# A change to a kernel

A Trainium2 kernel in raw Bass. Each change is traced through the code before it is run; then its result is given, and at the end why.

## The inputs

The reference program's inputs, by name, type and shape:

~~~text
x: float32 [4, 256, 128]
ctx_1024: float32 [4, 1601, 128]
L0_xattn_Wq: float32 [128, 128]
L0_xattn_bq: float32 [128]
L0_xattn_Wk: float32 [128, 128]
L0_xattn_bk: float32 [128]
L0_xattn_Wv: float32 [128, 128]
L0_xattn_bv: float32 [128]
L0_xattn_Wo: float32 [128, 128]
L0_xattn_bo: float32 [128]
L0_ffn_Wr: float32 [8, 128]
L0_ffn_W1: float32 [8, 128, 512]
L0_ffn_b1: float32 [8, 512]
L0_ffn_Wo: float32 [512, 128]
L0_ffn_bo: float32 [128]
L0_ffn_gamma: float32 [128]
L0_ffn_beta: float32 [128]
~~~

## The kernel

This version passes the check below. Parts that the changes do not touch are left out, as marked.

~~~python
from contextlib import ExitStack
import numpy as np
import concourse.bass as bass
from concourse import mybir
F32 = mybir.dt.float32
BF16 = mybir.dt.bfloat16
I32 = mybir.dt.int32
ALU = mybir.AluOpType
ACT = mybir.ActivationFunctionType
AX = mybir.AxisListType
P = 128
B, L, D = 4, 256, 128
NK = 1601
H, DH = 16, 8
TOPK = NK // 2
NI, NE = 512, 8
KC = 13
KR = NK - (KC - 1) * P
QT = L // P
G = 2 * QT
NG = B * H * QT // G
NT = B * H * QT
RING = 3
HR = 8
VD = DH + 1
PART = DH * 3
NSEG = 8
SEG = NK // NSEG
NV = 24
AIM = 8
LEAN = 0.2
SHIFT = 1.0
# ... lines 33 to 47 stand in the diff
        def sem(name):
            return es.enter_context(nc.semaphore(name))
        k_parts = nc.dram_tensor("k_parts", [B * H * PART, NK], BF16).ap()
        q_parts = [nc.dram_tensor(f"q_parts{g}", [B * H * PART, L], BF16).ap() for g in range(3)]
        tops = nc.dram_tensor("tops", [NG, P, G * 2], BF16).ap()
        SN, PN = RING * G * NK, KC * L
        arena = sb("arena", [P, SN + 2 * PN])
        S = arena[:, 0:SN]
        PT = [arena[:, SN + i * PN:SN + (i + 1) * PN].rearrange("p (c q) -> p c q", c=KC) for i in range(2)]
        y = [sb(f"y{i}", [P, NK]) for i in range(2)]
        drop = [sb(f"drop{i}", [P, NK], BF16) for i in range(G)]
        signs = sb("signs", [P, G, NK], mybir.dt.int8)
        kst_flat = sb("kst", [P, HR * NK], BF16)
# ... lines 61 to 66 stand in the diff
        hit = sb("hit", [P, G, NV - 1])
        pick = sb("pick", [P, 2 * G, NV - 1])
        sums = sb("sums", [P, 2 * G])
# ... lines 70 to 74 left out
        bad = sb("bad", [P, G])
        bad2 = sb("bad2", [P, G])
        badf = sb("badf", [1, 1])
        badi = sb("badi", [1, G + 1], I32)
        mx = sb("mx", [P, 2, G])
        shift = sb("shift", [P, NT])
        unit = sb("unit", [P, NT])
        nunit = sb("nunit", [P, NT])
        base = sb("base", [P, NT])
        trial = sb("trial", [P, NT])
        thr = sb("thr", [P, NT])
        nmax = sb("nmax", [P, NT])
        sgn = [sb(f"sgn{i}", [P, NT]) for i in range(2)]
# ... lines 88 to 94 left out
        lo, hi, mid, cnt, keep, w0, w1, w2 = (sb(n, [P, 1]) for n in ("lo", "hi", "mid", "cnt", "keep", "w0", "w1", "w2"))
# ... lines 96 to 98 left out
        ranks = sb("ranks", [P, NV - 1])
        firsts = sb("firsts", [P, NE])
        ones = sb("ones", [P, 1])
# ... lines 102 to 108 stand in the diff
        used = [0]
        def carve(n, dt=F32):
            a = arena[:, used[0]:used[0] + n]
            used[0] += n
            if dt == BF16:
                a = a.bitcast(BF16)
            return a
        wq, wk, wv, bvb, blocks = (carve(D) for _ in range(5))
        cT = [carve(NK) for _ in range(2)]
        cx = [carve(KC * (D + 1)).rearrange("p (c d) -> p c d", c=KC) for _ in range(2)]
        xin = [carve(QT * D).rearrange("p (t d) -> p t d", t=QT) for _ in range(2)]
        kf = [carve(NK) for _ in range(2)]
        kp = [[carve(NK // 2 + 1, BF16)[:, 0:NK] for _ in range(3)] for _ in range(2)]
        qf = [carve(L) for _ in range(2)]
        qp = [[carve(L // 2, BF16) for _ in range(3)] for _ in range(2)]
        kres = carve(NK)
        qres = carve(L)
        xn = carve(QT * D).rearrange("p (t d) -> p t d", t=QT)
        xnT = carve(L)
        gram = carve(D + 1)
        t1 = carve(D)
        krow = carve(D)
        nkrow = carve(D)
        cov = carve(D)
        mb = carve(H)
# ... lines 134 to 138 left out
        stats = carve(QT * 6).rearrange("p (t s) -> p t s", t=QT)
        agg = carve(QT * 2).rearrange("p (t s) -> p t s", t=QT)
        rstd = carve(QT)
        assert used[0] <= SN + 2 * PN
        T = QT * P
        def carve_from(slot):
            used[0] = slot * G * NK
        def each(n, m=B):
            return [carve(n) for _ in range(m)]
# ... lines 148 to 151 left out
        ecn, ecnT, x1, xn2, xnT2 = (each(T, 3) for _ in range(5))
# ... lines 153 to 155 left out
        b1s = carve(NI)
# ... lines 157 to 160 left out
        wfs = carve(NI // P * D).rearrange("p (c d) -> p c d", c=NI // P)
        hT = [carve(NI * QT).rearrange("p (c q) -> p c q", c=NI // P) for _ in range(2)]
        assert used[0] <= G * NK
# ... lines 164 to 169 stand in the diff
            return (V_all[:, e, c * P:c * P + P] if c < 3 else
                    V_all[:, NE + e // 3, e % 3 * P:e % 3 * P + P])
# ... lines 172 to 179 left out
        s_const = sem("s_const")
# ... lines 181 to 215 left out
        s_ev = sem("s_ev")
# ... lines 217 to 221 left out
        s_badc = sem("s_badc")
        s_bad = sem("s_bad")
        s_sel = sem("s_sel")
        s_msk = sem("s_msk")
        s_x = sem("s_x")
        s_exp = sem("s_exp")
# ... lines 228 to 234 stand in the diff
        s_epk = sem("s_epk")
        s_epb = sem("s_epb")
# ... lines 237 to 256 left out
        s_ads = sem("s_ads")
        s_st2 = sem("s_st2")
        s_sd2 = sem("s_sd2")
# ... lines 260 to 270 stand in the diff
            return ps[:, CHAIN[b], 0:T]
        def ps_up(b, c):
            return ps[:, UP[b] + c // 2, c % 2 * T:c % 2 * T + T]
        ps_down = ps[:, 7, 0:T]
        ps_mask = ps[:, 2, 0:T]
        def S_at(g, k, a=0, n=NK):
            at = (g % RING * G + k) * NK + a
            return S[:, at:at + n]
        def S_dyn(g, k):
            return S[:, bass.ds(k * NK + g % RING * G * NK, NK)]
# ... lines 281 to 288 left out
        def _(sp):
            def column(vec):
                return vec.rearrange("(p a) -> p a", a=1)
            full = (KC - 1) * P
            def stacked(n):
                if n >= HR:
                    sp.wait_ge(s_x, XN * (n - HR + 1))
# ... lines 296 to 298 left out
                for g in range(3):
                    at = slice(PART * g, PART * (g + 1))
                    sp.dma_start(kst[at, n % HR, :], k_parts[rows, :]).then_inc(s_stk, 16)
                    sp.dma_start(qst[at, n % HR, :], q_parts[g][rows, :]).then_inc(s_stk, 16)
# ... lines 303 to 313 left out
            def inputs(b):
# ... lines 315 to 319 left out
                sp.dma_start(xin[i], x[b * L:b * L + L, :].rearrange("(t p) d -> p t d", p=P)).then_inc(s_pin[i], 16)
                sp.dma_start(cx[i][:, 0:KC - 1, 0:D],
                             ctx[b * NK:b * NK + full, :].rearrange("(c p) d -> p c d", p=P)).then_inc(s_pin[i], 16)
                sp.dma_start(cx[i][0:KR, KC - 1, 0:D], ctx[b * NK + full:(b + 1) * NK, :]).then_inc(s_pin[i], 16)
# ... lines 324 to 326 left out
            for dst, src in ((ident[:], ident_in), (wq, WqT), (bkc[:], column(bk)),
                             (bvb, bv.rearrange("(a d) -> a d", a=1).broadcast_to([P, D]))):
                sp.dma_start(dst, src).then_inc(s_w, 16)
# ... lines 330 to 339 stand in the diff
                    sp.wait_ge(s_pout[b % 2], 12 * 16)
                if b == 2:
# ... lines 342 to 345 left out
                for g in range(3):
                    dst = q_parts[g][rows, :].rearrange("(r j) q -> r j q", j=3)
                    for j in range(3):
                        sp.dma_start(dst[:, j, :], qp[b % 2][g]).then_inc(s_pout[b % 2], 16)
# ... lines 350 to 352 left out
                dst = k_parts[rows, :].rearrange("(r j) k -> r j k", j=3)
                for j in range(3):
                    sp.dma_start(dst[:, j, :], kp[b % 2][j]).then_inc(s_pout[b % 2], 16)
            for i in range(2):
# ... lines 357 to 363 stand in the diff
                        sp.dma_start(V_all[:, NE + e // 3, 0:n * P].rearrange("p (e n) -> p e n", e=n),
                                     W1[e:e + n, :, 3 * P:].rearrange("e d n -> d e n")).then_inc(s_ew, 16)
                if s == NG:
                    sp.wait_ge(s_msk, G * (NG - RING + 1))
                    for b in range(B):
                        sp.dma_start(xb[b].rearrange("p (n d) -> p n d", n=QT),
                                     x[b * T:b * T + T, :].rearrange("(n p) d -> p n d", p=P)).then_inc(s_ex, 16)
# ... lines 371 to 376 stand in the diff
            for s in range(NG + 4):
                on = stages(s)
                if on[1]:
                    highest(s - 1)
                if on[5]:
# ... lines 382 to 385 left out
            for b in range(B):
                sp.wait_ge(s_fin, b + 1)
                sp.dma_start(out[b * T:b * T + T, :].rearrange("(n p) d -> p n d", p=P),
                             ey[b].rearrange("p (n d) -> p n d", n=QT)).then_inc(s_out, 16)
            sp.wait_ge(s_out, 16 * B)
        @block.gpsimd
        def _(pool):
            for i in range(2):
                pool.memset(cx[i][:, :, D:D + 1], 1.0)
            pool.memset(ones[:], 1.0)
# ... lines 396 to 399 left out
            pool.memset(V_all[:].rearrange("p c (a d) -> p (c a) d", d=VD)[:, :, DH:VD], 1.0)
# ... lines 401 to 422 left out
            def first_step(g, h):
                pool.wait_ge(s_cnt[0], G * g + (h + 1) * QT)
                for j in range(QT):
                    t = g * G + h * QT + j
                    pool.tensor_scalar(trial[:, col(t)], sgn[0][:, col(t)], nunit[:, col(t)], base[:, col(t)],
                                       ALU.mult, ALU.add).then_inc(s_thr[1], 1)
# ... lines 429 to 436 left out
            def second_step(g, h):
# ... lines 438 to 446 left out
                for j in range(QT):
                    t = g * G + h * QT + j
                    pool.tensor_scalar(trial[:, col(t)], f_u[:, col(j)], gain[:, col(j)], trial[:, col(t)],
                                       ALU.mult, ALU.add).then_inc(s_thr[2], 1)
# ... lines 451 to 455 left out
            def third_step(g, h):
# ... lines 457 to 469 left out
                for j in range(QT):
                    t = g * G + h * QT + j
                    pool.tensor_scalar(trial[:, col(t)], f_u[:, col(j)], gain[:, col(j)], goal[:, col(h * QT + j)],
                                       ALU.mult, ALU.add).then_inc(s_thr[3], 1)
            def settle(g):
# ... lines 475 to 507 left out
                pool.tensor_scalar(bad[:], bad[:], -LOST, LOST, ALU.mult, ALU.add)
                pool.drain()
                pool.tensor_tensor(bad[:], bad[:], nxt, ALU.add).then_inc(s_badr, 1)
            pool.wait_ge(s_st0, B)
            for s in range(NG + 4):
                on = stages(s)
                if on[1]:
# ... lines 515 to 518 left out
                if s == NG:
                    pool.wait_ge(s_ex, 16 * B)
                    for h in range(B):
                        pool.tensor_tensor(xb[h].rearrange("p (n d) -> p n d", n=QT),
                                           xb[h].rearrange("p (n d) -> p n d", n=QT),
                                           bob[:].unsqueeze(1).broadcast_to([P, QT, D]), ALU.add).then_inc(s_exb, 1)
                if on[1]:
# ... lines 526 to 530 left out
                if on[2]:
                    settle(s - 2)
# ... lines 533 to 545 stand in the diff
            act.wait_ge(s_w, 16 * NW)
            for b in range(B + 1):
# ... lines 548 to 550 left out
                if b > 0:
                    act.wait_ge(s_kr, b)
                    act.activation(kp[(b - 1) % 2][1], kres, ACT.Copy).then_inc(s_k1, 1)
                if b < B:
# ... lines 555 to 558 left out
                    act.activation(kf[b % 2], psf[:, 0:NK], ACT.Identity, bias=bkc[:])
                    act.activation(kp[b % 2][0], psf[:, 0:NK], ACT.Identity, bias=bkc[:]).then_inc(s_kc, 1)
# ... lines 561 to 563 left out
                if b < B:
                    act.wait_ge(s_pxt, b + 1)
                    act.activation(xnT, ps[:, 6, 0:L], ACT.Copy).then_inc(s_pxc, 1)
            act.wait_ge(s_st0, B)
            def count(g, r, k):
                t = g * G + k
                if r == 0:
                    if k == 0 and g >= 1:
                        act.wait_ge(s_cnt[3], G * g)
                    act.wait_ge(s_ev, t + 1)
                else:
                    act.wait_ge(s_thr[r], t + 1)
                act.activation(signs[:, k, :], S_at(g, k), ACT.Sign, bias=trial[:, col(t)], scale=-1.0,
                               accum_out=sgn[r % 2][:, col(t)]).then_inc(s_cnt[r], 1)
            def weights(g, i):
# ... lines 579 to 589 stand in the diff
            def deviation(h):
                act.wait_ge(s_st1, h + 1)
                act.activation(estd[h], eag[h][:, :, 1], ACT.Sqrt, bias=eps5[:]).then_inc(s_sd1, 1)
            def normed_T(h):
                act.wait_ge(s_xt, h + 1)
                act.activation(xnT2[h], ps_chain(h), ACT.Copy).then_inc(s_xc, 1)
            def choice_T(h):
                act.wait_ge(s_ot, h + 1)
                act.activation(oneT_b[h], ps_chain(h)[0:NE, :], ACT.Copy)
                act.activation(oneT[h], ps_chain(h)[0:NE, :], ACT.Copy).then_inc(s_oc, 1)
# ... lines 600 to 606 left out
            def early_parts(s, k):
                for b in range(B - 1):
                    if (s, k) == (NG, 1):
                        heads_back(b)
                    if (s, k) == (NG, 2):
                        deviation(b)
                    if (s, k) == (NG, 3):
                        normed_T(b)
                    if (s, k) == (NG + 1, 0):
                        choice_T(b)
                if (s, k) == (NG + 3, 0):
# ... lines 618 to 634 stand in the diff
            normed_T(3)
            choice_T(3)
# ... lines 637 to 640 left out
        def _(pe):
            pe.wait_ge(s_w, 16 * NW)
            def values(b, first, last, done):
                if first == 0:
# ... lines 645 to 649 left out
                for c in range(first, last):
                    m = P if c < KC - 1 else KR
                    mm = pe.matmul(ps[0:m, 4 + (c - first) // 4, (c - first) % 4 * D:(c - first) % 4 * D + D],
                                   cT[b % 2][:, c * P:c * P + m], wv, start=True, stop=True)
                mm.then_inc(done, 1)
            def keys(b, first):
                if b > 0:
                    pe.wait_ge(s_kc, b)
                for c in range(first, first + 2):
                    n = min(512, NK - 512 * c)
                    mm = pe.matmul(ps[:, c, 0:n], wk, cT[b % 2][:, 512 * c:512 * c + n], start=True, stop=True)
                if first == 2:
                    mm.then_inc(s_k, 1)
            def moments_by_k(b):
# ... lines 664 to 666 left out
                pe.matmul(ps[:, 7, 2 * D:2 * D + 1], wk, gram[:, D:D + 1], start=True, stop=True).then_inc(s_mk2, 1)
            def covariance(b):
                pe.wait_ge(s_mk2c, b + 1)
                pe.matmul(ps[:, 7, 0:D], wk, t1, start=True, stop=False)
                pe.matmul(ps[:, 7, 0:D], krow[0:1, :], nkrow[0:1, :], start=False, stop=True).then_inc(s_cv, 1)
            def spread(b):
                pe.wait_ge(s_cvc, b + 1)
                pe.wait_ge(s_qp, b + 1)
                pe.matmul(ps[:, 6, 0:L], cov, qf[b % 2], start=True, stop=True).then_inc(s_z, 1)
            def variance(b):
                pe.wait_ge(s_zc, b + 1)
                for t in range(QT):
                    q = slice(t * P, t * P + P)
                    pe.matmul(ps[:, 7, t * 32:t * 32 + H], zq[:, q], heads1[:], start=True, stop=True)
                    mm = pe.matmul(ps[:, 7, t * 32 + H:t * 32 + 2 * H], qf[b % 2][:, q], mb, start=True, stop=True)
                mm.then_inc(s_vm, 1)
            def queries(b):
                pe.wait_ge(s_pxn, b + 1)
                for t in range(QT):
                    mm = pe.transpose(ps[:, 6, t * P:t * P + P], xn[:, t, :], ident[:])
                mm.then_inc(s_pxt, 1)
# ... lines 688 to 691 left out
                for c in range(KC):
                    m = P if c < KC - 1 else KR
                    mm = pe.matmul(ps[:, 7, 0:D + 1], cx[b % 2][0:m, c, 0:D], cx[b % 2][0:m, c, :],
                                   start=(c == 0), stop=(c == KC - 1))
                mm.then_inc(s_m, 1)
                pe.wait_ge(s_pxc, b + 1)
                pe.matmul(ps[:, 6, 0:L], wq, xnT, start=True, stop=True).then_inc(s_q, 1)
            for b in range(B + 1):
# ... lines 700 to 711 left out
                if b < B:
                    values(b, 8, KC, s_vb)
# ... lines 714 to 718 left out
            def weights(g, i):
                x = g * 2 * XN + i
                h, j = i // XN, i % XN
# ... lines 722 to 729 stand in the diff
                    m = P if c < KC - 1 else KR
                    q = (c - XC * j) * L
                    pe.matmul(ps_x(x)[0:m, q:q + L], kst[0:3 * PART + 2, n % HR, c * P:c * P + m],
                              qst[0:3 * PART + 2, n % HR, :], start=True, stop=False)
                    for t in range(QT):
# ... lines 735 to 755 stand in the diff
                if k % QT == 0:
                    pe.wait_ge(s_stk, 96 * (n + 1))
                if t >= 1:
                    pe.wait_ge(s_ev, t)
                for a in range(0, NK, 512):
                    m = min(512, NK - a)
                    mm = pe.matmul(psf[:, a:a + m], qst[0:3 * PART, n % HR, k % QT * P:k % QT * P + P],
                                   kst[0:3 * PART, n % HR, a:a + m], start=True, stop=True)
                mm.then_inc(s_sc, 1)
            def heads_back(h):
                pe.wait_ge(s_hn, h + 1)
                if h == 3:
                    pe.wait_ge(s_exp, 2 * XN * NG)
                for t in range(QT):
                    mm = pe.transpose(ps_chain(h)[:, t * P:t * P + P], ecn[h][:, t * P:t * P + P], ident[:])
                mm.then_inc(s_hb, 1)
            def project(h):
                pe.wait_ge(s_hc, h + 1)
                for t in range(QT):
                    mm = pe.matmul(ps_chain(h)[:, t * P:t * P + P], ecnT[h][:, t * P:t * P + P], wo[:],
                                   start=True, stop=True)
                mm.then_inc(s_wo, 1)
            def normed_T(h):
                pe.wait_ge(s_xn, h + 1)
                for t in range(QT):
                    mm = pe.transpose(ps_chain(h)[:, t * P:t * P + P], xn2[h][:, t * P:t * P + P], ident[:])
                mm.then_inc(s_xt, 1)
            def route(h):
                pe.wait_ge(s_xc, h + 1)
                for t in range(QT):
                    mm = pe.matmul(ps_chain(h)[:, t * NE:t * NE + NE], xnT2[h][:, t * P:t * P + P], wr[:],
                                   start=True, stop=True)
                mm.then_inc(s_rt, 1)
            def choice_T(h):
                pe.wait_ge(s_one, h + 1)
                for t in range(QT):
                    mm = pe.transpose(ps_chain(h)[0:NE, t * P:t * P + P], eone[h][:, t, :], ident[:])
                mm.then_inc(s_ot, 1)
# ... lines 794 to 801 left out
            def up(h, e):
                if e == 0:
# ... lines 804 to 807 left out
                    if h == 2:
                        pe.wait_ge(s_exp, 2 * XN * NG)
# ... lines 810 to 817 left out
                for c in range(NI // P):
                    mm = pe.matmul(ps_up(h, c), w1_at(e, c), xm[e % 2][:, 0:T],
                                   start=False, stop=(e == NE - 1 and c % 2 == 1))
                mm.then_inc(s_xu, 1)
# ... lines 822 to 828 stand in the diff
                    for c in range(NI // P):
                        mm = pe.matmul(ps_down[:, t * P:t * P + P], hT[h][:, c, t * P:t * P + P], wfs[:, c, :],
                                       start=(c == 0), stop=(c == NI // P - 1))
                mm.then_inc(s_dn, 1)
            def early_parts(s, k):
                for b in range(B - 1):
                    if (s, k) == (NG, 0):
                        heads_back(b)
                    if (s, k) == (NG, 1):
                        project(b)
                    if (s, k) == (NG, 2):
                        normed_T(b)
                    if (s, k) == (NG, 3):
                        route(b)
                if (s, k) == (NG + 1, 0):
                    for b in range(B - 1):
                        choice_T(b)
                if s == NG + 1 and k > 0:
                    up(0, k - 1)
                if s == NG + 2:
                    up(0, 3 + k)
                if (s, k) == (NG + 3, 0):
                    up(0, 7)
# ... lines 852 to 892 stand in the diff
                    early_parts(s, 3)
            down(0)
# ... lines 895 to 914 left out
        def _(dve):
# ... lines 916 to 932 left out
            def copy_values(b, first, last, ready, done):
# ... lines 934 to 937 left out
                at = slice(b * H * VD, (b + 1) * H * VD)
# ... lines 939 to 953 left out
            def mask_covariance(b):
                dve.wait_ge(s_cv, b + 1)
                dve.tensor_tensor(cov, ps[:, 7, 0:D], blocks, ALU.mult).then_inc(s_cvc, 1)
            def copy_spread(b):
                dve.wait_ge(s_z, b + 1)
                dve.tensor_tensor(zq, ps[:, 6, 0:L], qf[b % 2], ALU.mult).then_inc(s_zc, 1)
# ... lines 960 to 980 left out
            def query_parts(b):
                dve.wait_ge(s_m, b + 1)
                dve.tensor_scalar(gram, ps[:, 7, 0:D + 1], 1.0 / NK, None, ALU.mult).then_inc(s_mc, 1)
# ... lines 984 to 996 left out
            for b in range(B + 1):
# ... lines 998 to 1002 left out
                if b == 0:
                    dve.wait_ge(s_w, 16 * NW)
                    dve.wait_ge(s_const, 16 * NCONST)
# ... lines 1006 to 1015 left out
                if b < B:
                    copy_values(b, 8, KC, s_vb, s_vbc)
                if b > 0:
                    copy_variance(b - 1)
                if b < B:
# ... lines 1021 to 1026 stand in the diff
                t = g * G + k
                dve.wait_ge(s_cnt[3], t + 1)
                sc = S_at(g, k)
                dve.scalar_tensor_tensor(y[k % 2][:], sc, trial[:, col(t)], sc, ALU.is_le, ALU.mult)
            def candidates(k):
                dve.drain()
                for i in range(NSEG):
                    e = (i + 1) * SEG if i < NSEG - 1 else NK
                    dve.max(cand[:, k, 8 * i:8 * i + 8], y[k % 2][:, i * SEG:e])
            def order(g):
                dve.drain()
                for i in range(3):
                    for k in range(G):
                        dve.max(top[:, k, 8 * i:8 * i + 8], cand[:, k, :])
                    if i == 0:
                        dve.tensor_scalar(rank[:], sgn[1][:, col(g * G, G)], 0.5, TOPK - NK / 2 + 0.25, ALU.mult, ALU.add)
                        dve.tensor_reduce(seg8[:], cand[:, :, 7:8 * NSEG:8], AX.X, ALU.max)
                    if i < 2:
# ... lines 1045 to 1047 left out
                        if i == 0:
                            dve.tensor_scalar(rank[:], rank[:], 2.0 ** 23, -2.0 ** 23, ALU.add, ALU.add)
                        dve.drain()
                dve.drain().then_inc(s_top, 1)
# ... lines 1052 to 1058 stand in the diff
                dve.tensor_tensor(w0[:], mid[:], top_s, ALU.max)
                dve.drain()
                dve.tensor_tensor(hi[:], hi[:], mid[:], ALU.add)
                dve.drain()
                dve.scalar_tensor_tensor(hi[:], hi[:], 1.0 / BIG, w0[:], ALU.add, ALU.add)
                dve.drain()
                with dve.Fori(0, BISECT):
                    dve.tensor_tensor(mid[:], lo[:], hi[:], ALU.add)
# ... lines 1067 to 1073 stand in the diff
                    dve.tensor_scalar(w0[:], keep[:], 1.0, BIG, ALU.subtract, ALU.mult)
                    dve.tensor_tensor(w1[:], keep[:], mid[:], ALU.mult)
                    dve.drain()
                    dve.tensor_tensor(w0[:], w0[:], w1[:], ALU.add)
                    dve.tensor_tensor(w2[:], mid[:], w1[:], ALU.subtract)
                    dve.drain()
                    dve.tensor_tensor(lo[:], lo[:], w0[:], ALU.max)
                    dve.scalar_tensor_tensor(w2[:], keep[:], BIG, w2[:], ALU.mult, ALU.add)
                    dve.drain()
                    dve.tensor_tensor(hi[:], hi[:], w2[:], ALU.min)
# ... lines 1084 to 1114 stand in the diff
                for t in range(QT):
                    ins = dve.tensor_tensor(ecn[h][:, t * P:t * P + P].rearrange("p (a d) -> p a d", d=DH),
                                            hq[:, t, :, 0:DH],
                                            rz[h][:, t * H:t * H + H].unsqueeze(2).broadcast_to([P, H, DH]), ALU.mult)
                ins.then_inc(s_hn, 1)
            def statistics(src, h):
                for t in range(QT):
                    dve.bn_stats(est[h][:, t, :], src[h][:, t * P:t * P + P])
# ... lines 1123 to 1126 left out
            def residual(h):
                dve.wait_ge(s_exb, h + 1)
                dve.wait_ge(s_wo, h + 1)
                dve.tensor_tensor(x1[h], ps_chain(h), xb[h], ALU.add)
# ... lines 1131 to 1141 left out
            def choose(h):
                logits = ps_chain(h)[:, 0:QT * NE].rearrange("p (t e) -> p t e", e=NE)
                top1 = emx[h].unsqueeze(2).broadcast_to([P, QT, NE])
                dve.wait_ge(s_rt, h + 1)
                dve.tensor_reduce(emx[h], logits, AX.X, ALU.max)
# ... lines 1147 to 1149 left out
                dve.tensor_tensor(elog[h], elog[h], firsts[:].unsqueeze(1).broadcast_to([P, QT, NE]), ALU.mult)
                dve.drain()
                dve.tensor_reduce(emx[h], elog[h], AX.X, ALU.max)
# ... lines 1153 to 1160 left out
            def add_up(h):
                dve.wait_ge(s_ads, 2 * h + 2)
                dve.wait_ge(s_dn, h + 1)
                dve.tensor_tensor(ey[h], ps_down, xnb[h], ALU.add)
                dve.drain()
# ... lines 1166 to 1171 stand in the diff
                    q = slice(t * P, t * P + P)
# ... lines 1173 to 1179 stand in the diff
                for b in range(B - 1):
                    if (s, k) == (NG, 0):
                        divide(b)
                    if (s, k) == (NG, 1):
                        residual(b)
                    if (s, k) == (NG, 2):
                        norm(b)
                    if (s, k) == (NG + 1, 0):
                        choose(b)
                if s == NG + 1 and k > 0:
                    tokens(0, k - 1)
                if s == NG + 2:
                    tokens(0, 3 + k)
                if (s, k) == (NG + 3, 0):
                    tokens(0, 7)
# ... lines 1195 to 1202 stand in the diff
                dve.drain()
# ... lines 1204 to 1211 stand in the diff
                rows = dve.value_load(badi[0:1, G:G + 1], min_val=0, max_val=G * MOST)
                with dve.If(rows > 0):
                    with dve.Fori(0, G) as k:
                        mine = dve.value_load(badi[0:1, bass.ds(k, 1)], min_val=0, max_val=MOST)
                        with dve.If(mine >= int(LOST)):
                            bisect(g, k)
                            break_tie(g, k, ALU.is_ge, ALU.is_lt)
                        with dve.Else():
                            with dve.If(mine > 0):
                                dve.tensor_copy(lo[:], thr[:, col_dyn(g, k)])
                                dve.tensor_copy(hi[:], thr[:, col_dyn(g, k)])
                                dve.drain()
                                break_tie(g, k, ALU.is_gt, ALU.is_le)
            def mask(g, k):
                if g >= 1:
                    dve.wait_ge(s_x, (2 * (g - 1) + k // QT + 1) * XN)
                dve.tensor_scalar(drop[k][:], S_at(g, k), thr[:, col(g * G + k)], -BIG,
                                  ALU.is_lt, ALU.mult).then_inc(s_msk, 1)
            for s in range(NG + 4):
# ... lines 1231 to 1244 stand in the diff
                    mask(s - 3, 2)
                    mask(s - 3, 3)
# ... lines 1247 to 1268 stand in the diff
                    highest(s)
                if s >= NG:
                    early_parts(s, 3)
# ... lines 1272 to 1294 left out
def kernel(**inputs):
# ... lines 1296 to 1298 left out
    a = {k: np.asarray(v) for k, v in inputs.items()}
    head_of = np.arange(P) // DH
    arrays = {
        "x": a["x"].reshape(B * L, D),
# ... lines 1303 to 1307 left out
        "WoT": a["L0_xattn_Wo"].T, "bo": a["L0_xattn_bo"],
        "WrT": a["L0_ffn_Wr"].T, "W1": a["L0_ffn_W1"], "b1": a["L0_ffn_b1"],
        "Wf": a["L0_ffn_Wo"], "bf": a["L0_ffn_bo"],
        "gamma": a["L0_ffn_gamma"], "beta": a["L0_ffn_beta"],
        "ident": np.eye(P, dtype=np.float32),
        "blocks": (head_of[:, None] == head_of[None, :]).astype(np.float32),
# ... lines 1314 to 1319 stand in the diff
    for name in arrays:
        arrays[name] = np.ascontiguousarray(arrays[name])
        args.append(nc.dram_tensor(f"in_{name}", arrays[name].shape, F32, kind="ExternalInput").ap())
    args.append(nc.dram_tensor("out", (B * L, D), F32, kind="ExternalOutput").ap())
    build(nc, *args)
    r = run(nc, [{f"in_{k}": v for k, v in arrays.items()}], core_ids=[0])
    return r.results[0]["out"].reshape(B, L, D)
~~~

## The check

Each version is built for the chip and then run in the instruction-level simulator with its race detector on. The run must end, and the outputs must be finite and agree with the reference within bounds. A version can fail by a data race, a semaphore race, a deadlock, NaN or inf, wrong values, a read of memory that it has not written, or a refusal by the build. The simulator fills memory that was never written with NaN and refuses most reads of bytes that still belong to an earlier tile.

## Change 1, to the kernel above

~~~diff
--- before.py
+++ after.py
@@ -33,15 +33,16 @@
 SLOPE = 1.0 / (2 * NK * 0.4)
 STIFF0, STIFF1 = 400.0, 600.0
 AIMED = float(NK - 2 * (TOPK - AIM))
-XC = 4
-XN = 4
+XC = 2
+XN = 7
+XB = 3
 BISECT = 48
 BIG = 1e30
 LOST = 1024.0
 MOST = P * (int(LOST) + 1)
 QSCALE = float(1.0 / np.sqrt(DH))
 def build(nc, x, ctx, ctxT, WqT, bq, WkT, bk, WvT, bv, WoT, bo, WrT, W1, b1, Wf, bf, gamma, beta,
-          ident_in, blocks_in, heads_in, ranks_in, firsts_in, picks_in, out):
+          ident_in, blocks_in, heads_in, ranks_in, firsts_in, adds_in, picks_in, out):
     with ExitStack() as es:
         def sb(name, shape, dt=F32):
             return es.enter_context(nc.sbuf_tensor(name, shape, dt))
@@ -61,6 +62,8 @@
         kst = kst_flat[:].rearrange("p (a k) -> p a k", a=HR)
         qst = sb("qst", [P, HR, L], BF16)
         V_all = sb("V_all", [P, KC, B * H * VD])
+        parts = [sb(f"parts{i}", [P, L]) for i in range(2)]
+        adds = sb("adds", [P, VD])
         heads_q = sb("heads_q", [P, NG * G * VD])
         cand = sb("cand", [P, G, NSEG * 8])
         top = sb("top", [P, G, NV])
@@ -102,7 +105,7 @@
         wo = sb("wo", [P, D])
         wr = sb("wr", [P, NE])
         bqc, bkc = sb("bqc", [P, 1]), sb("bkc", [P, 1])
-        bob, bfb, gab, beb = (sb(n, [P, D]) for n in ("bob", "bfb", "gab", "beb"))
+        bob = sb("bob", [P, D])
         eps5, eps12 = sb("eps5", [P, 1]), sb("eps12", [P, 1])
         ps = es.enter_context(nc.psum_tensor("ps", [P, 8, 512], F32))
         psf = ps[:].rearrange("p a b -> p (a b)")
@@ -164,6 +167,7 @@
         carve_from(1)
         hT += [carve(NI * QT).rearrange("p (c q) -> p c q", c=NI // P) for _ in range(2)]
         xnb, x1b, ey = (each(T) for _ in range(3))
+        bfb, gab, beb = (carve(D) for _ in range(3))
         assert used[0] <= 2 * G * NK
         assert NE + (NE + 2) // 3 < KC and NI == 4 * P and B == 4 and 3 * P <= (B - 1) * H * VD
         def w1_at(e, c):
@@ -228,7 +232,11 @@
         s_tw = sem("s_tw")
         s_tst = sem("s_tst")
         s_tld = sem("s_tld")
+        s_pz = sem("s_pz")
+        s_late = sem("s_late")
         s_av = sem("s_av")
+        s_pt = sem("s_pt")
+        s_cb = sem("s_cb")
         s_ao = sem("s_ao")
         s_ex = sem("s_ex")
         s_ew = sem("s_ew")
@@ -260,11 +268,13 @@
         s_fin = sem("s_fin")
         s_out = sem("s_out")
         NW = 6
-        NCONST = 11
-        ps_heads = ps[:, 3, P:P + G * VD]
-        ps_bad = ps[0:1, 7, 0:G]
+        NCONST = 9
+        ps_parts = ps[:, 7, 0:L]
+        ps_heads = ps[:, 7, L:L + QT * VD]
         def ps_x(x):
-            return psf[:, (4 + x % 2 * 2) * 512:(6 + x % 2 * 2) * 512]
+            return ps[:, 4 + x % XB, :]
+        def ps_bad(g):
+            return ps_x(g * 2 * XN)[0:1, 0:G]
         CHAIN = [0, 1, 2, 6]
         UP = [0, 0, 4, 0]
         def ps_chain(b):
@@ -330,10 +340,9 @@
             for dst, src in ((bqc[:], column(bq)), (blocks, blocks_in), (heads1[:], heads_in)):
                 sp.dma_start(dst, src).then_inc(s_const, 16)
             inputs(1)
-            for dst, src in ((ranks, ranks_in), (firsts, firsts_in), (wo, WoT), (wr, WrT)):
+            for dst, src in ((ranks, ranks_in), (firsts, firsts_in), (adds, adds_in), (wo, WoT), (wr, WrT)):
                 sp.dma_start(dst[:, :], src).then_inc(s_const, 16)
-            for dst, src in ((bob, bo), (bfb, bf), (gab, gamma), (beb, beta)):
-                sp.dma_start(dst[:, :], src.rearrange("(a d) -> a d", a=1).broadcast_to([P, D])).then_inc(s_const, 16)
+            sp.dma_start(bob[:], bo.rearrange("(a d) -> a d", a=1).broadcast_to([P, D])).then_inc(s_const, 16)
             for b in range(B):
                 rows = slice(b * H * PART, (b + 1) * H * PART)
                 if b >= 2:
@@ -357,7 +366,7 @@
                 sp.wait_ge(s_pout[i], 12 * 16 * (B // 2))
             def epilogue_loads(s):
                 if s == NG - 1:
-                    sp.wait_ge(s_av, NT // B * (B - 1))
+                    sp.wait_ge(s_av, NT // QT // B * (B - 1))
                     sp.dma_start(V_all[:, 0:NE, 0:3 * P], W1[:, :, 0:3 * P].rearrange("e d n -> d e n")).then_inc(s_ew, 16)
                     for e in range(0, NE, 3):
                         n = min(3, NE - e)
@@ -371,6 +380,10 @@
                     sp.dma_start(b1s[0:NE, :], b1).then_inc(s_ew, 16)
                     sp.wait_ge(s_x, 2 * XN * (NG - 2))
                     sp.dma_start(picks, picks_in).then_inc(s_epk, 16)
+                if s == NG + 2:
+                    sp.wait_ge(s_msk, NT)
+                    for dst, src in ((bfb, bf), (gab, gamma), (beb, beta)):
+                        sp.dma_start(dst, src.rearrange("(a d) -> a d", a=1).broadcast_to([P, D])).then_inc(s_late, 16)
                 if s == NG + 1:
                     sp.wait_ge(s_msk, G * (NG - RING + 2))
                     sp.dma_start(wfs, Wf.rearrange("(c p) d -> p c d", p=P)).then_inc(s_ew, 16)
@@ -533,13 +546,13 @@
                 if s == NG:
                     pool.wait_ge(s_epk, 16)
                     pool.tensor_copy(picks_b, picks).then_inc(s_epb, 1)
-            pool.wait_ge(s_msk, NT)
+            pool.wait_ge(s_late, 48)
             for h in range(B):
                 pool.wait_ge(s_xn, h + 1)
                 for dst, src, vec in ((xnb, xn2, bfb), (x1b, x1, beb)):
                     pool.tensor_tensor(dst[h].rearrange("p (n d) -> p n d", n=QT),
                                        src[h].rearrange("p (n d) -> p n d", n=QT),
-                                       vec[:].unsqueeze(1).broadcast_to([P, QT, D]), ALU.add).then_inc(s_ads, 1)
+                                       vec.unsqueeze(1).broadcast_to([P, QT, D]), ALU.add).then_inc(s_ads, 1)
         @block.scalar
         def _(act):
             act.wait_ge(s_cset1, 1)
@@ -579,11 +592,21 @@
                 x = g * 2 * XN + i
                 h, j = i // XN, i % XN
                 if j == 0 and g >= 1:
-                    act.wait_ge(s_av, (g - 1) * G + (h + 1) * QT)
+                    act.wait_ge(s_av, (g - 1) * 2 + h + 1)
                 act.wait_ge(s_x, x + 1)
                 n, m = (XC, P) if j < XN - 1 else (KC - XC * j, KR)
                 act.activation(PT[h][0:m, XC * j:XC * j + n, :],
                                ps_x(x)[0:m, 0:n * L].rearrange("p (c q) -> p c q", c=n), ACT.Exp).then_inc(s_exp, 1)
+            def copy_parts(g, h):
+                n = g * 2 + h
+                act.wait_ge(s_av, n + 1)
+                if n >= 2:
+                    act.wait_ge(s_cb, n - 1)
+                act.activation(parts[h][:], ps_parts, ACT.Copy).then_inc(s_pt, 1)
+            def heads_out(g, h):
+                n = g * 2 + h
+                act.wait_ge(s_cb, n + 1)
+                act.activation(heads_q[:, n * QT * VD:(n + 1) * QT * VD], ps_heads, ACT.Copy).then_inc(s_ao, 1)
             def heads_back(h):
                 act.wait_ge(s_hb, h + 1)
                 act.activation(ecnT[h], ps_chain(h), ACT.Copy).then_inc(s_hc, 1)
@@ -618,17 +641,43 @@
                     gelu(0)
             for s in range(NG + 4):
                 on = stages(s)
-                if on[1]:
-                    for k in range(G):
-                        count(s - 1, 0, k)
-                for i in range(2 * XN):
+                def counts(r, h):
+                    if on[1]:
+                        for k in range(h * QT, h * QT + QT):
+                            count(s - 1, r, k)
+                def exps(first, last):
                     if on[3]:
-                        weights(s - 3, i)
-                    if on[1] and i < 6:
-                        count(s - 1, 1 + i // 2, i % 2 * 2)
-                        count(s - 1, 1 + i // 2, i % 2 * 2 + 1)
-                    if s >= NG and i % 2 == 1:
-                        early_parts(s, i // 2)
+                        for i in range(first, last):
+                            weights(s - 3, i)
+                counts(0, 0)
+                if on[4]:
+                    copy_parts(s - 4, 1)
+                counts(0, 1)
+                counts(1, 0)
+                if on[4]:
+                    heads_out(s - 4, 1)
+                counts(1, 1)
+                exps(0, 3)
+                counts(2, 0)
+                exps(3, 6)
+                if s >= NG:
+                    early_parts(s, 0)
+                counts(2, 1)
+                exps(6, 9)
+                if s >= NG:
+                    early_parts(s, 1)
+                counts(3, 0)
+                exps(9, 12)
+                if on[3]:
+                    copy_parts(s - 3, 0)
+                if s >= NG:
+                    early_parts(s, 2)
+                counts(3, 1)
+                exps(12, 14)
+                if on[3]:
+                    heads_out(s - 3, 0)
+                if s >= NG:
+                    early_parts(s, 3)
             heads_back(3)
             deviation(3)
             last_deviation(0)
@@ -722,8 +771,8 @@
                 n = g * 2 + h
                 if i == 0:
                     pe.wait_ge(s_tld, 64 * (g + 1))
-                if x >= 2:
-                    pe.wait_ge(s_exp, x - 1)
+                if x >= XB:
+                    pe.wait_ge(s_exp, x - XB + 1)
                 if j == 0:
                     pe.wait_ge(s_msk, (n + 1) * QT)
                 for c in range(XC * j, min(XC * j + XC, KC)):
@@ -735,21 +784,31 @@
                         mm = pe.matmul(ps_x(x)[0:m, q + t * P:q + t * P + P], drop[h * QT + t][:, c * P:c * P + m],
                                        ident_b[:], start=False, stop=(t == QT - 1))
                 mm.then_inc(s_x, 1)
-            def head(g, k):
-                h = k // QT
+            def values_of(g, h):
                 n = g * 2 + h
                 pe.wait_ge(s_exp, (n + 1) * XN)
-                if k == 0 and g >= 1:
-                    pe.wait_ge(s_ao, g)
+                if n >= 1:
+                    pe.wait_ge(s_ao, n)
+                else:
+                    pe.wait_ge(s_pz, 1)
                 for c in range(KC):
                     m = P if c < KC - 1 else KR
-                    mm = pe.matmul(ps_heads[:, k * VD:k * VD + VD], PT[h][0:m, c, k % QT * P:k % QT * P + P],
-                                   V_all[0:m, c, n * VD:n * VD + VD],
-                                   start=(c == 0), stop=(c == KC - 1))
+                    at = c % 4 * 32
+                    mm = pe.matmul(ps_parts[at:at + VD, :], V_all[0:m, c, n * VD:n * VD + VD], PT[h][0:m, c, :],
+                                   start=(c < 4), stop=(c >= KC - 4))
                 mm.then_inc(s_av, 1)
+            def add_parts(g, h):
+                n = g * 2 + h
+                pe.wait_ge(s_pt, n + 1)
+                for t in range(QT):
+                    mm = pe.matmul(ps_heads[:, t * VD:t * VD + VD], parts[h][:, t * P:t * P + P], adds[:],
+                                   start=True, stop=True)
+                mm.then_inc(s_cb, 1)
             def marks(g):
                 pe.wait_ge(s_badr, g + 1)
-                pe.matmul(ps_bad, ones[:], bad[:], start=True, stop=True).then_inc(s_badc, 1)
+                if g >= 1:
+                    pe.wait_ge(s_exp, g * 2 * XN - XB + 1)
+                pe.matmul(ps_bad(g), ones[:], bad[:], start=True, stop=True).then_inc(s_badc, 1)
             def scores(s, k):
                 t = s * G + k
                 n = s * 2 + k // QT
@@ -822,7 +881,7 @@
             def down(h):
                 pe.wait_ge(s_gl, NI // P * (h + 1))
                 if h == 0:
-                    pe.wait_ge(s_exp, 2 * XN * NG)
+                    pe.wait_ge(s_ao, 2 * NG)
                 else:
                     pe.wait_ge(s_st2, h)
                 for t in range(QT):
@@ -852,41 +911,36 @@
             scores(0, 0)
             for s in range(NG + 4):
                 on = stages(s)
-                if s == NG:
-                    pe.wait_ge(s_ev, NT)
+                def exps(first, last):
+                    if on[3]:
+                        for i in range(first, last):
+                            weights(s - 3, i)
+                if on[4]:
+                    values_of(s - 4, 1)
+                if on[0]:
+                    scores(s, 1)
+                if on[4]:
+                    add_parts(s - 4, 1)
                 if on[3]:
                     marks(s - 3)
-                if on[4]:
-                    head(s - 4, 2)
-                if on[3]:
-                    weights(s - 3, 0)
-                if on[4]:
-                    head(s - 4, 3)
-                if on[3]:
-                    weights(s - 3, 1)
-                if on[0]:
-                    scores(s, 1)
+                exps(0, 6)
                 if s >= NG:
                     early_parts(s, 0)
-                if on[3]:
-                    weights(s - 3, 2)
-                    weights(s - 3, 3)
                 if on[0]:
                     scores(s, 2)
+                exps(6, 9)
                 if s >= NG:
                     early_parts(s, 1)
                 if on[3]:
-                    head(s - 3, 0)
-                    head(s - 3, 1)
-                    weights(s - 3, 4)
-                    weights(s - 3, 5)
+                    values_of(s - 3, 0)
                 if on[0]:
                     scores(s, 3)
+                exps(9, 12)
+                if on[3]:
+                    add_parts(s - 3, 0)
                 if s >= NG:
                     early_parts(s, 2)
-                if on[3]:
-                    weights(s - 3, 6)
-                    weights(s - 3, 7)
+                exps(12, 14)
                 if on[5]:
                     scores(s + 1, 0)
                 if s >= NG:
@@ -1021,6 +1075,7 @@
                     query_parts(b)
                 if b > 0:
                     search_starts(b - 1)
+            dve.memset(ps_parts, 0.0).then_inc(s_pz, 1)
             for i in range(2):
                 dve.wait_ge(s_pout[i], 12 * 16 * (B // 2))
             def select(g, k):
@@ -1052,7 +1107,7 @@
             def bisect(g, k):
                 sc = S_dyn(g, k)
                 top_s = nmax[:, col_dyn(g, k)]
-                dve.tensor_scalar(y[1][:], sc, 1.0, None, ALU.mult, ALU.min, accum_out=lo[:])
+                dve.tensor_scalar(y[0][:], sc, 1.0, None, ALU.mult, ALU.min, accum_out=lo[:])
                 dve.tensor_scalar(mid[:], top_s, -1.0, None, ALU.mult)
                 dve.drain()
                 dve.tensor_tensor(hi[:], mid[:], lo[:], ALU.subtract)
@@ -1067,7 +1122,7 @@
                     dve.drain()
                     dve.tensor_scalar(mid[:], mid[:], 0.5, None, ALU.mult)
                     dve.drain()
-                    dve.tensor_scalar(y[1][:], sc, mid[:], None, ALU.is_ge, ALU.add, accum_out=cnt[:])
+                    dve.tensor_scalar(y[0][:], sc, mid[:], None, ALU.is_ge, ALU.add, accum_out=cnt[:])
                     dve.drain()
                     dve.tensor_scalar(keep[:], cnt[:], TOPK - 0.5, None, ALU.is_ge)
                     dve.drain()
@@ -1084,31 +1139,28 @@
                     dve.drain()
             def break_tie(g, k, above, under):
                 sc = S_dyn(g, k)
-                dve.tensor_scalar(y[1][:], sc, hi[:], None, above, ALU.add, accum_out=cnt[:])
+                dve.tensor_scalar(y[0][:], sc, hi[:], None, above, ALU.add, accum_out=cnt[:])
                 dve.drain()
                 dve.tensor_scalar(keep[:], cnt[:], -1.0, float(TOPK), ALU.mult, ALU.add)
-                dve.tensor_scalar(y[1][:], sc, lo[:], 0.5, ALU.is_ge, ALU.mult)
-                dve.drain()
-                dve.scalar_tensor_tensor(y[1][:], sc, hi[:], y[1][:], under, ALU.mult)
-                dve.drain()
-                dve.tensor_tensor_scan(y[1][:], y[1][:], y[1][:], 0.0, ALU.add, ALU.add)
-                dve.drain()
-                dve.tensor_scalar(y[1][:], y[1][:], keep[:], -BIG, ALU.is_gt, ALU.mult)
-                dve.drain()
-                dve.scalar_tensor_tensor(y[1][:], sc, hi[:], y[1][:], under, ALU.mult)
-                dve.drain()
-                dve.tensor_tensor(sc, sc, y[1][:], ALU.add)
+                dve.tensor_scalar(y[0][:], sc, lo[:], 0.5, ALU.is_ge, ALU.mult)
+                dve.drain()
+                dve.scalar_tensor_tensor(y[0][:], sc, hi[:], y[0][:], under, ALU.mult)
+                dve.drain()
+                dve.tensor_tensor_scan(y[0][:], y[0][:], y[0][:], 0.0, ALU.add, ALU.add)
+                dve.drain()
+                dve.tensor_scalar(y[0][:], y[0][:], keep[:], -BIG, ALU.is_gt, ALU.mult)
+                dve.drain()
+                dve.scalar_tensor_tensor(y[0][:], sc, hi[:], y[0][:], under, ALU.mult)
+                dve.drain()
+                dve.tensor_tensor(sc, sc, y[0][:], ALU.add)
                 dve.tensor_copy(thr[:, col_dyn(g, k)], lo[:])
                 dve.drain()
-            def heads_out(g):
-                dve.wait_ge(s_av, G * (g + 1))
-                dve.tensor_copy(heads_q[:, g * G * VD:(g + 1) * G * VD], ps_heads).then_inc(s_ao, 1)
             def by_tile(a):
                 return a.rearrange("p (n d) -> p n d", d=D)
             def divide(h):
                 a = h * H * QT
                 dve.drain()
-                dve.wait_ge(s_ao, NG // B * (h + 1))
+                dve.wait_ge(s_ao, 2 * NG // B * (h + 1))
                 hq = heads_q[:, a * VD:(a + H * QT) * VD].rearrange("p (a t d) -> p t a d", t=QT, d=VD)
                 dve.reciprocal(rz[h].rearrange("p (t a) -> p t a", t=QT), hq[:, :, :, DH])
                 dve.drain()
@@ -1166,6 +1218,8 @@
                 statistics(ey, h).then_inc(s_st2, 1)
             def finish(h):
                 dve.wait_ge(s_sd2, h + 1)
+                if h == 0:
+                    dve.wait_ge(s_late, 48)
                 dve.reciprocal(estd[h], estd[h])
                 dve.drain()
                 for t in range(QT):
@@ -1173,7 +1227,7 @@
                     dve.tensor_scalar(ey[h][:, q], ey[h][:, q], eag[h][:, t, 0:1], estd[h][:, t:t + 1],
                                       ALU.subtract, ALU.mult)
                 dve.drain()
-                dve.tensor_tensor(by_tile(ey[h]), by_tile(ey[h]), gab[:].unsqueeze(1).broadcast_to([P, QT, D]), ALU.mult)
+                dve.tensor_tensor(by_tile(ey[h]), by_tile(ey[h]), gab.unsqueeze(1).broadcast_to([P, QT, D]), ALU.mult)
                 dve.drain()
                 dve.tensor_tensor(ey[h], ey[h], x1b[h], ALU.add).then_inc(s_fin, 1)
             def early_parts(s, k):
@@ -1195,8 +1249,6 @@
             def evict(s, k):
                 t = s * G + k
                 dve.wait_ge(s_sc, t + 1)
-                if k == 2 and s >= 3:
-                    dve.wait_ge(s_av, (s - 3) * G + 2)
                 dve.tensor_scalar(S_at(s, k), psf[:, 0:NK], shift[:, col(t)], None,
                                   ALU.add, ALU.max, accum_out=mx[:, s % 2, col(k)]).then_inc(s_ev, 1)
             def highest(s):
@@ -1204,8 +1256,8 @@
                 dve.tensor_scalar(nmax[:, col(s * G, G)], mx[:, s % 2, :], -1.0, None, ALU.mult).then_inc(s_nm, 1)
             def verify(g):
                 dve.wait_ge(s_badc, g + 1)
-                dve.tensor_copy(badi[:, 0:G], ps_bad)
-                dve.tensor_reduce(badf[:], ps_bad, AX.X, ALU.add)
+                dve.tensor_copy(badi[:, 0:G], ps_bad(g))
+                dve.tensor_reduce(badf[:], ps_bad(g), AX.X, ALU.add)
                 dve.drain()
                 dve.tensor_copy(badi[:, G:G + 1], badf[:])
                 dve.drain()
@@ -1231,14 +1283,13 @@
                 on = stages(s)
                 if on[2]:
                     select(s - 2, 0)
+                    candidates(0)
+                    select(s - 2, 1)
+                    candidates(1)
                 if on[3]:
                     verify(s - 3)
                     mask(s - 3, 0)
                     mask(s - 3, 1)
-                if on[2]:
-                    candidates(0)
-                if on[4]:
-                    heads_out(s - 4)
                 if on[0]:
                     evict(s, 0)
                 if on[3]:
@@ -1247,22 +1298,20 @@
                 if s >= NG:
                     early_parts(s, 0)
                 if on[2]:
-                    select(s - 2, 1)
-                    candidates(1)
+                    select(s - 2, 2)
+                    candidates(2)
                 if on[0]:
                     evict(s, 1)
-                if s >= NG:
-                    early_parts(s, 1)
                 if on[2]:
-                    select(s - 2, 2)
-                    candidates(2)
                     select(s - 2, 3)
+                    candidates(3)
                 if on[0]:
                     evict(s, 2)
                 if s >= NG:
+                    early_parts(s, 1)
+                if s >= NG:
                     early_parts(s, 2)
                 if on[2]:
-                    candidates(3)
                     order(s - 2)
                 if on[0]:
                     evict(s, 3)
@@ -1314,6 +1363,7 @@
         "heads": (head_of[:, None] == np.arange(H)[None, :]).astype(np.float32),
         "ranks": np.tile(np.arange(1, NV, dtype=np.float32), (P, 1)),
         "firsts": np.tile(np.arange(NE, 0, -1, dtype=np.float32), (P, 1)),
+        "adds": np.tile(np.eye(32, VD, dtype=np.float32), (4, 1)),
         "picks": np.repeat(np.eye(NE, dtype=np.float32), P, axis=1),
     }
     args = []
~~~

### Trace

1. The diff, in order.
- Constants: XC 4→2, XN 4→7, new XB=3. `adds_in` joins the arguments.
- SBUF: `parts[2]` [P,256], `adds` [P,9]. `bfb, gab, beb` move into arena slot 1.
- Semaphores s_pz, s_late, s_pt, s_cb. NCONST 11→9.
- PSUM: `ps_parts` bank 7 cols 0:256, `ps_heads` bank 7 cols 256:274, `ps_x` one bank of 4, 5, 6, `ps_bad(g)` inside `ps_x(14g)`.
- SP: const loads, the s_av threshold, the late loads. Pool: waits s_late 48.
- ACT: `weights` waits on s_av per half, new `copy_parts`/`heads_out`, a new loop order.
- PE: `weights` ring of XB, `values_of`, `add_parts`, `marks`, `down`, a new loop order without the s_ev NT wait.
- DVE: memset of `ps_parts`, bisect and tie on y[0], `heads_out` removed, `divide` and `finish` waits, `evict` without its s_av wait, a new loop order.
- Host: "adds".

2. XC/XN. KC=13, so j=0..5 take two chunks and j=6 takes c=12 with KR = 1601-1536 = 65 rows. ACT uses `(KC - XC * j, KR)` = (1, 65) at j=6. Two chunks of 256 fp32 fill 512 columns, one bank. Chunk two's `start=True` clears the bank's bits, but chunk one's group has already ended. Closed.

3. Ring of three banks. x writes bank 4+x%3 after `pe.wait_ge(s_exp, x - XB + 1)`, so x=3 waits for 1, x=14 for 12, x=447 for 445: the exp of x-3 has finished reading. `marks(g)` waits s_exp ≥ 14g-2 for the same bank. `weights(g,0)` then overwrites the marks only after `s_msk`, and the masks follow `verify` on DVE. Closed.

4. Column-tiled values. c%4*32 gives output partitions 0, 32, 64, 96, with 9 rows each. `start=(c < 4)` opens each quadrant once, and c=9..12 close quadrants 1, 2, 3, 0. The Trainium skill's PSUM page puts the zero region at bank × written quadrants, so the four groups do not clear one another. Rows 9..31 stay at the memset zero, guarded for n=0 by `pe.wait_ge(s_pz, 1)`. `adds` = eye(32,9) tiled four times, which sums the quadrants.

5. Hand-off around bank 7. s_av n+1 → `copy_parts` → s_pt n+1 → `add_parts` → s_cb n+1 → `heads_out` → s_ao n+1 → next `values_of` waits `s_ao, n`. No two engines hold the bank together. `divide(h)` waits 16(h+1), matching 16 halves per batch. The W1 load waits 128//2//4*3 = 48 halves, which is batches 0 to 2. Closed.

6. Constants count. The const loads are three, then five, then `bob`: 9 = NCONST. The late loads count 3*16 = 48. Their slot 1 region is loaded after s_msk NT. Closed.

7. y[0] in the repairs. `candidates(1)` drains after the reads of y[0] by `candidates(0)`, and `verify` precedes `select(s-2, 2)`. No y[0] value is live across it. Closed.

8. The removed s_ev NT wait on PE. `heads_back(0)` writes bank 0 after s_hn 1, which comes from `divide` on DVE at s=NG, behind evict(31,3) in DVE's FIFO. Closed.

9. Could the new engine orders wait on each other? Iteration s of PE begins:
- `values_of(s - 4, 1)`,
- `scores(s, 1)`,
- `add_parts(s - 4, 1)`,
- `marks(s - 3)`.

DVE's iteration s begins: select/candidates of s-2 for 0 and 1, then `verify(s - 3)`, masks 0 and 1, then `evict(s, 0)`.

10. Numbers for s=0..2. PE at s=0: scores(0,0) was issued before the loop; scores(0,1) has t=1 and waits s_ev ≥ 1. DVE evict(0,0) supplies it, as on[3] is off. At s=1, scores(1,0) came from the end of s=0, scores(1,1) has t=5 and needs s_ev ≥ 5, from evict(1,0). At s=2, t=9 needs evict(2,0), which follows select(0,0), select(0,1) and their candidates. These need s_cnt[3] ≥ 2, supplied by ACT's iteration 1 without any PE work of iteration 2. These trips run.

11. s=3. PE: on[4] is off, so first is scores(3,1): t = 13, `if t >= 1: pe.wait_ge(s_ev, t)` needs s_ev ≥ 13. Evictions through group 2 give 12, and the thirteenth is evict(3,0). DVE reaches evict(3,0) only past `verify(0)`, whose first line is `dve.wait_ge(s_badc, g + 1)`, that is s_badc ≥ 1. The only printed increment is in `marks`: `pe.matmul(ps_bad(g), ...).then_inc(s_badc, 1)`. `marks(0)` stands after scores(3,1) on PE.

12. Can either be relieved? The scores matmuls sit behind the wait on PE's own stream, and the skill's tensor engine page allows only LDWEIGHTS to be pulled ahead while MATMULs stay in program order, so `marks` cannot overtake. DVE is a strict FIFO, so evict(3,0) cannot pass verify(0). No other engine increments s_ev or s_badc in the printed lines. In the previous version `marks(s - 3)` stood ahead of `scores(s, 1)`, which broke this cycle. The `stages` body is left out, but its use as `verify(s - 3)` under on[3] and `evict(s, 0)` under on[0] puts both in s=3.

13. Weighing. The PSUM layout, counts and ring guards close. The cycle at s=3, PE waiting s_ev 13 → DVE waiting s_badc 1 → PE's `marks(0)`, holds on every schedule and arrives before any epilogue work. The forecast is a hang.

Verdict before the run: it deadlocks (chance of passing: 3 in 100).

### Result

The version deadlocked.

~~~text
DeadlockException: Deadlock detected!
simulate(): machine quiescent with 35 timeline(s) still parked — deadlock:
  core 0 I-1213: parked on SemWait { wait: SyncWait { sync_type: semaphore, id: 142, ant_name: Some("s_cnt2"), wait_mode: sem_ge_imm, wait_value: Some(10), wait_reg: None }, receive_overhead_ns: 35 }
  core 0 I-13236: parked on SemWait { wait: SyncWait { sync_type: semaphore, id: 150, ant_name: Some("s_badc"), wait_mode: sem_ge_imm, wait_value: Some(1), wait_reg: None }, receive_overhead_ns: 7 }
  core 0 I-227: parked on SemWait { wait: SyncWait { sync_type: semaphore, id: 154, ant_name: Some("s_x"), wait_mode: sem_ge_imm, wait_value: Some(7), wait_reg: None }, receive_overhead_ns: 0 }
  core 0 I-4975: parked on SemWait { wait: SyncWait { sync_type: semaphore, id: 154, ant_name: Some("s_x"), wait_mode: sem_ge_imm, wait_value: Some(1), wait_reg: None }, receive_overhead_ns: 8 }
[cut]
~~~

## Trying a fix

Step 11 found it: the message's DVE wait for `s_badc` 1 is `verify(0)`, while PE's `scores(3, 1)` needs `s_ev` 13 ahead of `marks(0)`. The printed `s_x` 1 and 7 waits match PE stopping before `weights(0, 0)`. `marks(s - 3)` must precede `scores(s, 1)`; `evict(3, 0)` cannot move up, since it overwrites the ring slot that `mask(0, 0)` reads.

~~~diff
--- before.py
+++ after.py
@@ -918,10 +918,10 @@
                 if on[4]:
                     values_of(s - 4, 1)
+                if on[3]:
+                    marks(s - 3)
                 if on[0]:
                     scores(s, 1)
                 if on[4]:
                     add_parts(s - 4, 1)
-                if on[3]:
-                    marks(s - 3)
                 exps(0, 6)
                 if s >= NG:
~~~

`marks(0)` needs only `s_badr` 1, from the settling of group 0 one iteration earlier, so `verify(0)`, the masks and `evict(3, 0)` can follow. For later groups the `s_exp` wait still guards the bank, and those exponentials precede it. Traced by hand, iterations 3 and 4 and the early epilogue then run through. No count or space changes. The remaining risk is a second fault in the new column-tiled bank 7 or in left-out lines, so passing is likely. Chance of passing: 80 in 100.

The patched version failed with a data race.

~~~text
RaceCondition: Single-core race (core 0)
WRITE(arena) without proper synchronization with prior op READ(arena) which is DVE instruction #266, but this WRITE is only synchronized with DVE instructions through #265.
Prior Instruction I-13370 : DVE TensorScalarPtr out=[dt.bfloat16@drop0_set:[[1601, 128], [1, 1601]]] in=[dt.float32@arena_set:[[25868, 128], [1, 1601]], dt.float32@thr_set:[[128, 128], [1, 1]], -1000000000000000000000000000000] op0=AluOpType.is_lt reverse0=False op1=AluOpType.mult reverse1=False apply_transpose=False is_tensor_scalar_addr=False is_scalar_tensor_tensor=False is_tensor_tensor_scan=False negate_second_output=False  update:S[s_msk]++1
[cut]
~~~

### A second try, on top of the first

The deadlock is gone, and a race that it hid now shows. The prior READ is a `mask(g, 0)`: it writes `drop0` and increments `s_msk`. It is DVE #266, while the write of `arena` is synchronized only through #265. `evict(s, 0)` writes `S_at(s, 0)`, and with RING = 3 that is the slot of `S_at(s - 3, 0)`. Before the change `candidates(0)`, whose first line is `dve.drain()`, stood between mask and evict; the change moved it ahead of `verify`. The wait on `s_sc` covers only earlier evictions, so queue order alone is left. A repair has to complete the mask's read first. `evict(s, 1)` to `evict(s, 3)` still have the drain in `candidates(2)` or a later one after their masks. One drain after `mask(s - 3, 1)` suffices and keeps the new order.

~~~diff
--- before.py
+++ after.py
@@ -1291,4 +1291,5 @@
                     mask(s - 3, 0)
                     mask(s - 3, 1)
+                    dve.drain()
                 if on[0]:
                     evict(s, 0)
~~~

The drain completes the reads of `mask(s - 3, 0)` and `mask(s - 3, 1)` before `evict(s, 0)` overwrites their slot. It waits on DVE's own work only, so it adds no cycle and changes no count. The `y`, `cand` and `mx` reuse was recounted, and each keeps a drain between its accesses. What remains is a later fault that the race hid, in the column-tiled sums or in the epilogue, where left-out lines such as those of `residual` matter. Chance of passing: 80 in 100.

The patched version passed the check.

The run confirms both edits together: the queue cycle and the ring-slot race are gone in the check; the patched version was not run on a chip. That the racing write is `evict(s, 0)` was inferred from the code. The patch cures both faults and keeps the change's layout, but gives up `scores(s, 1)` ahead of `marks(s - 3)`. The drain also runs from s = NG on, where no eviction follows. The first try named bank 7 and left-out lines as the remaining risk; the race that followed lay in neither, but in the printed order of DVE's loop.

## Why change 1 failed

Two rules decide the case. A wait must not precede, on its own queue, the increment that it depends on. This comes from the code; the Trainium skill's tensor engine page keeps MATMULs in program order and its PSUM page makes VectorE's queue strict FIFO, so a chip would hang too. Before the change `marks(s - 3)` stood ahead of `scores(s, 1)`.

The second rule comes from the race detector's message: a write has to be ordered behind the completion of an earlier read of the same bytes, and issue order on VectorE does not count as that. The masks of s-3 read the ring slots that the evictions of s refill. The `s_sc` wait traces back to earlier evictions, not to the masks. The drain that opens `candidates(0)` used to supply the missing order. In the new order nothing between `mask(s - 3, 0)` and `evict(s, 0)` did so, until the drain was put back there.

The trace in hindsight. The forecast of a hang was right. Steps 11 and 12 decided it, and they hold.

The trace did not examine `evict(s, 0)`, which in the new order follows the masks of s-3 on the same ring slot with no drain between. The run after the first try showed that some completion order is needed there. Step 9 had listed that very order, but asked only whether the engines could wait on each other.

Step 12 inferred the behaviour of `stages`, whose body is left out. The first result settled nothing about bank 7, the quadrant accumulation, the late loads or the y[0] reuse, because that run stopped before `marks(0)`. The patched version keeps those parts and passed the check.

To carry over. When work is reordered on one engine's in-order queue, take each moved wait's number in the first iteration where all pipeline stages involved are active. Follow its producer through the other engine's queue to see whether it needs an increment now placed later on the first queue. Then, on an engine other than TensorE, look at each pair of accesses to the same bytes on the reordered engine of which at least one is a write, and check that a drain or wait still orders the later one behind the completion of the earlier one; it need not be the one that stood there before.
